# Two-layer graph network with edge attention and layer normalisation

A Trainium2 kernel in raw Bass, and a series of changes to it. Each change is traced through the code, then its result is given.

The kernel takes 50,000 node rows of width 256 and 196 edge tiles of 128 lanes, in 28 groups of seven tiles. In the first layer the sync engine loads node blocks and edge lines and stores node blocks, Pool gathers source and destination rows by index, the tensor engine sums and projects the source rows, and the scalar and vector engines drain PSUM, build selectors and normalise. Attention logits, segmented scans and an exponential follow, and the second layer reuses the row buffers before Pool scatters its rows into `out`. Many buffers have two halves chosen by s, the parity of the group. Semaphores that count groups, tiles or 16 per DMA order the engines and the halves.

## The inputs

The reference program's inputs, by name, type and shape:

~~~text
x: float32 [50000, 256]
src: int32 [25000]
dst: int32 [25000]
edge_attr_64: float32 [25000, 64]
L0_gnn_W: float32 [256, 256]
L0_gnn_b: float32 [256]
L1_gnn_W: float32 [256, 256]
L1_gnn_A: float32 [1, 576]
~~~

## The kernel

This version passes the check below. Parts that the changes do not touch are left out, as marked.

~~~python
from contextlib import ExitStack
import numpy as np
import concourse.bass as bass
from concourse import mybir
F32 = mybir.dt.float32
BF16 = mybir.dt.bfloat16
I32 = mybir.dt.int32
ALU = mybir.AluOpType
ACT = mybir.ActivationFunctionType
P = 128
N, D, E, DE = 50000, 256, 25000, 64
HALVES = D // P
GT = 7
TILES = 196
GROUPS = TILES // GT
GE = GT * P
EPAD = TILES * P
HT = TILES // 2
RB = 14
BLOCK = P * RB
LAST_BLOCK = N - BLOCK
EPS = 1e-5
ALPHA = 0.2
BIG = 1e37
PAD_DST = 65535
FAR = 65536
CODE = P + 1
assert BLOCK * (GROUPS - 1) < N <= BLOCK * GROUPS and GROUPS % 2 == 0 and TILES == GROUPS * GT
DMA = 16
def gnn_kernel(nc, x, src_lane, src_line, dst_line, dst_lane, dst_next_lane, dst_carry_lane,
               dst_rows, dst_prev_rows, dst_next_rows, dst_up_rows, dst_up_next_rows, code_step,
               attr_t, w0_t, w1_t, w1, b0, att, out):
    table = nc.dram_tensor("row_table", (N + EPAD, D), F32).ap()
    by_edge = nc.dram_tensor("rows_by_edge", (GROUPS, P, GT * D), F32).ap()
# ... lines 35 to 41 left out
    def block_of(blocks, whole, g):
        if isinstance(g, int) and g == GROUPS - 1:
            return whole[LAST_BLOCK:N, :].rearrange("(p r) d -> p (r d)", r=RB)
        return blocks[g]
    ctx = ExitStack()
    with ctx:
        def sb(name, shape, dt=F32):
            return ctx.enter_context(nc.sbuf_tensor(name, shape, dt))
        def ps(name, shape, dt=F32):
            return ctx.enter_context(nc.psum_tensor(name, shape, dt))
        def sem(name):
            return ctx.enter_context(nc.semaphore(name))
        def pair(name):
            return [sem(f"{name}{s}") for s in range(2)]
# ... lines 56 to 64 left out
        att_edge = sb("att_edge", [DE, 1])
        src_idx = sb("src_idx", [P, TILES], I32)
        rep_idx = sb("rep_idx", [P, TILES], I32)
        row_idx = sb("row_idx", [P, TILES], I32)
        dst_l = sb("dst_l", [P, TILES], I32)
# ... lines 70 to 88 left out
        scrap = sb("scrap", [P, GT, D], BF16)
        idx_now = sb("idx_now", [P, 2, 2, GT], I32)
        e_stats = sb("e_stats", [P, GT, 6])
        e_twice = sb("e_twice", [P, GT])
# ... lines 93 to 105 left out
        XB = RB * D
# ... lines 107 to 120 left out
        def view(parts, *shape):
            n = int(np.prod(shape))
            a = arena[0:parts, taken[0]:taken[0] + n]
            taken[0] += n
            if len(shape) == 2:
                a = a.rearrange("p (a b) -> p a b", a=shape[0])
            return a
        def rows(parts=HT):
            return view(parts, 2, P)
# ... lines 130 to 138 left out
        l_next, l_src = (view(P, TILES).bitcast(I32) for _ in range(2))
        w1_nat = view(P, HALVES, D)
        w1_sb = view(P, HALVES, D)
        dst_float = view(P, TILES)
        attr_sb = view(DE, 2, GE)
        att_wide = view(P, 4, P)
        ps_t = ps("ps_t", [P, 2, 512])
        ps_y = ps("ps_y", [P, 2, 512])
        ps_d = ps("ps_d", [P, 3, 512])
        ps_m = ps("ps_m", [P, 512])
        loaded = sem("loaded")
        consts_ready = sem("consts_ready")
        dve_step = sem("dve_step")
        wide_ready = sem("wide_ready")
        u_ready = sem("u_ready")
        tails_ready = sem("tails_ready")
        tails_row = sem("tails_row")
        chain_ready = sem("chain_ready")
        chain_cols = sem("chain_cols")
        flip_ready = sem("flip_ready")
        flipped = sem("flipped")
        exp_ready = sem("exp_ready")
        exp_done = sem("exp_done")
        setup_done = sem("setup_done")
        gathers_open = sem("gathers_open")
        x_loaded = pair("x_loaded")
        one_stored = pair("one_stored")
        two_stored = pair("two_stored")
        x_shifted, n_stat, n_aggr, n_vars = sem("x_shifted"), sem("n_stat"), sem("n_aggr"), sem("n_vars")
        n_inv_ready, n_rstd_ready, n_bias_ready = sem("n_inv_ready"), sem("n_rstd_ready"), sem("n_bias_ready")
        x_normed = sem("x_normed")
        search_ready, match_done = sem("search_ready"), sem("match_done")
        row_loaded = pair("row_loaded")
        row_kept = pair("row_kept")
        row_staged, row_dotted, logit_done = sem("row_staged"), sem("row_dotted"), sem("logit_done")
        attr_loaded = pair("attr_loaded")
        attr_done = sem("attr_done")
        class Layer:
            def __init__(self, tag):
                self.line_loaded = pair(tag + "_line_loaded")
                self.src_loaded = pair(tag + "_src_loaded")
                self.dst_loaded = pair(tag + "_dst_loaded")
                self.stored = pair(tag + "_stored")
                self.select_ready = sem(tag + "_select_ready")
                self.t_ready = sem(tag + "_t_ready")
                self.t_copied = sem(tag + "_t_copied")
                self.y_ready = sem(tag + "_y_ready")
                self.y_copied = sem(tag + "_y_copied")
                self.y_used = sem(tag + "_y_used")
# ... lines 188 to 194 left out
                self.normed = sem(tag + "_normed")
                self.staged = sem(tag + "_staged")
        one, two = Layer("a"), Layer("b")
        block = ctx.enter_context(nc.Block())
        SETUP_LOADS = 15
        @block.sync
        def _(sp):
            for dst, src in (
# ... lines 203 to 206 left out
                (att_edge[:], att[2 * D:2 * D + DE].rearrange("(p c) -> p c", c=1)),
                (src_idx[:], src_lane), (dst_l[:], dst_lane), (carry_l[:], dst_carry_lane),
                (l_next, dst_next_lane), (a_dst, dst_rows), (a_prev, dst_prev_rows),
                (a_next, dst_next_rows), (a_up, dst_up_rows), (a_up_next, dst_up_next_rows),
                (code_sb, code_step),
            ):
                sp.dma_start(dst, src, allow_slow_non_contiguous=True).then_inc(loaded, DMA)
            sp.wait_ge(setup_done, 1)
            def load_line(ly, g, s, first, with_src):
                if not first:
                    sp.wait_ge(ly.select_ready, g - 1)
                sp.dma_start(dst_line_sb[:, s, :], dst_groups[g].partition_broadcast(P)).then_inc(ly.line_loaded[s], DMA)
                if with_src:
                    sp.dma_start(src_line_sb[:, s, :], src_groups[g].partition_broadcast(HT)).then_inc(ly.line_loaded[s], DMA)
            def load_x(g, s):
                sp.dma_start(x_in[:, s].rearrange("p r d -> p (r d)"), block_of(x_blocks, x, g)).then_inc(x_loaded[s], DMA)
            def store_x(g, s):
                sp.wait_ge(x_normed, g + 1)
                if isinstance(g, int) and g == GROUPS - 1:
                    sp.wait_ge(one_stored[1 - s], DMA * GROUPS // 2)
                    sp.wait_ge(two_stored[1 - s], DMA * GROUPS // 2)
                sp.dma_start(block_of(t_blocks, table[0:N, :], g), x_one[:, s].rearrange("p r d -> p (r d)")).then_inc(one_stored[s], DMA)
                sp.dma_start(block_of(o_blocks, out, g), x_two[:, s].rearrange("p r d -> p (r d)")).then_inc(two_stored[s], DMA)
            def store_rep(g, s):
                sp.wait_ge(one.normed, g + 1)
                sp.dma_start(rep_blocks[g], dst_rows_sb[:, s].rearrange("p k d -> p (k d)")).then_inc(one.stored[s], DMA)
            for g in range(2):
                load_x(g, g)
                load_line(one, g, g, True, True)
            store_x(0, 0)
            load_x(2, 0)
            load_line(one, 2, 0, False, True)
            with sp.Fori(0, (GROUPS - 4) // 2) as i:
                for s in (1, 0):
                    g = 2 * i + (3 if s else 4)
                    store_x(g - 2, s)
                    load_x(g, s)
                    load_line(one, g, s, False, True)
                    store_rep(g - 3, 1 - s)
            g = GROUPS - 1
            store_x(g - 2, 1)
            load_x(g, 1)
            load_line(one, g, 1, False, True)
            store_rep(g - 3, 0)
            store_x(g - 1, 0)
            store_rep(g - 2, 1)
            store_x(g, 1)
            store_rep(g - 1, 0)
            store_rep(g, 1)
            def load_attr(g, s):
                sp.dma_start(attr_sb[:, s, :], attr_groups[g]).then_inc(attr_loaded[s], DMA)
            def keep(g, s, it):
                sp.wait_ge(row_loaded[s], GT * DMA * (it + 1))
                sp.dma_start(by_edge[g], src_rows_sb[:, s].rearrange("p k d -> p (k d)")).then_inc(row_kept[s], DMA)
            for s in range(2):
                sp.wait_ge(one_stored[s], DMA * GROUPS // 2)
                sp.wait_ge(two_stored[s], DMA * GROUPS // 2)
            sp.dma_start(w1_sb, w1_t.rearrange("(h p) n -> p h n", p=P)).then_inc(loaded, DMA)
            load_attr(0, 0)
            load_attr(1, 1)
            with sp.Fori(0, GROUPS // 2 - 1) as i:
                for s in range(2):
                    keep(2 * i + s, s, i)
                    sp.wait_ge(attr_done, 2 * i + s + 1)
                    load_attr(2 * i + s + 2, s)
            for s in range(2):
                keep(GROUPS - 2 + s, s, GROUPS // 2 - 1)
            def load_two(g, s, it, first):
                load_line(two, g, s, first, False)
                if not first:
                    sp.wait_ge(two.t_ready, GT * (g - 1))
                sp.dma_start(src_rows_sb[:, s].rearrange("p k d -> p (k d)"), by_edge[g]).then_inc(two.src_loaded[s], DMA)
                if not first:
                    sp.wait_ge(two.stored[s], GT * DMA * it)
                sp.dma_start(dst_rows_sb[:, s].rearrange("p k d -> p (k d)"), rep_blocks[g]).then_inc(two.dst_loaded[s], DMA)
            for s in range(2):
                sp.wait_ge(row_kept[s], DMA * GROUPS // 2)
                sp.wait_ge(one.stored[s], DMA * GROUPS // 2)
            sp.wait_ge(row_dotted, GROUPS)
            for s in range(2):
                load_two(s, s, 0, True)
            with sp.Fori(1, GROUPS // 2) as i:
                for s in range(2):
                    load_two(2 * i + s, s, i, False)
        @block.gpsimd
        def _(pool):
            nc.gpsimd.memset(ident[:], 0.0).then_inc(consts_ready, 1)
            nc.gpsimd.memset(dst_rows_sb[:], 0.0).then_inc(consts_ready, 1)
            nc.gpsimd.memset(zeros_r, 0.0).then_inc(consts_ready, 1)
            nc.gpsimd.memset(ones_r, 1.0).then_inc(consts_ready, 1)
            nc.gpsimd.iota(lane_code[:], [[GT, P]], base=1, channel_multiplier=0,
                           allow_small_or_imprecise_dtypes=True).then_inc(consts_ready, 1)
            pool.wait_ge(consts_ready, 5)
            nc.gpsimd.affine_select(out=ident[:], in_=ident[:], compare_op=ALU.not_equal, fill=1.0,
                                    base=0, pattern=[[-1, P]], channel_multiplier=1).then_inc(consts_ready, 1)
            pool.wait_ge(setup_done, 1)
            def gather(dst, src, idx, k, bound, done_sem):
                pool.indirect_dma_start(
                    out=dst, out_offset=None, in_=src,
                    in_offset=bass.IndirectOffsetOnAxis(ap=idx[:, k:k + 1], axis=0),
                    bounds_check=bound, oob_is_err=False).then_inc(done_sem, DMA)
            def gather_one(g, s, it, first):
                if not first:
                    pool.wait_ge(one.src_loaded[s], GT * DMA * it)
                    pool.wait_ge(one.dst_loaded[s], GT * DMA * it)
                nc.gpsimd.tensor_copy(idx_now[:, s, 0, :], src_idx[:, bass.ds(g * GT, GT)]).then_inc(one.staged, 1)
                nc.gpsimd.tensor_copy(idx_now[:, s, 1, :], rep_idx[:, bass.ds(g * GT, GT)]).then_inc(one.staged, 1)
                if not first:
                    pool.wait_ge(one.t_ready, GT * (g - 1))
                pool.wait_ge(one.staged, 2 * g + 2)
                pool.sem_inc(gathers_open, 1)
                for k in range(GT):
                    gather(src_rows_sb[:, s, k, :], x, idx_now[:, s, 0], k, N - 1, one.src_loaded[s])
                if not first:
                    pool.wait_ge(one.stored[s], DMA * it)
                    pool.sem_inc(gathers_open, 1)
                for k in range(GT):
                    gather(dst_rows_sb[:, s, k, :], x, idx_now[:, s, 1], k, N - 1, one.dst_loaded[s])
            for s in range(2):
                gather_one(s, s, 0, True)
            with pool.Fori(1, GROUPS // 2) as i:
                for s in range(2):
                    gather_one(2 * i + s, s, i, False)
            for s in range(2):
                pool.wait_ge(one_stored[s], DMA * GROUPS // 2)
                pool.wait_ge(one.stored[s], DMA * GROUPS // 2)
            pool.wait_ge(match_done, GROUPS + 1)
            def gather_row(g, s, it, first):
                if not first:
                    pool.wait_ge(row_loaded[s], GT * DMA * it)
                nc.gpsimd.tensor_copy(idx_now[:, s, 0, :], row_idx[:, bass.ds(g * GT, GT)]).then_inc(row_staged, 1)
                if not first:
                    pool.wait_ge(row_kept[s], DMA * it)
                    pool.wait_ge(row_dotted, g - 1)
                pool.wait_ge(row_staged, g + 1)
                pool.sem_inc(gathers_open, 1)
                for k in range(GT):
                    gather(src_rows_sb[:, s, k, :], table, idx_now[:, s, 0], k, N + EPAD - 1, row_loaded[s])
            pool.wait_ge(one.t_ready, TILES)
            for s in range(2):
                pool.wait_ge(one.src_loaded[s], GT * DMA * GROUPS // 2)
                pool.wait_ge(one.dst_loaded[s], GT * DMA * GROUPS // 2)
            for s in range(2):
                gather_row(s, s, 0, True)
            with pool.Fori(1, GROUPS // 2) as i:
                for s in range(2):
                    gather_row(2 * i + s, s, i, False)
            for s in range(2):
                pool.wait_ge(two_stored[s], DMA * GROUPS // 2)
                pool.wait_ge(row_loaded[s], GT * DMA * GROUPS // 2)
            def scatter(g, s, it, first):
                if not first:
                    pool.wait_ge(two.stored[s], GT * DMA * it)
                nc.gpsimd.tensor_copy(idx_now[:, s, 1, :], rep_idx[:, bass.ds(g * GT, GT)]).then_inc(two.staged, 1)
                pool.wait_ge(two.staged, g + 1)
                pool.wait_ge(two.normed, g + 1)
                pool.sem_inc(gathers_open, 1)
                for k in range(GT):
                    pool.indirect_dma_start(
                        out=out, out_offset=bass.IndirectOffsetOnAxis(ap=idx_now[:, s, 1, k:k + 1], axis=0),
                        in_=dst_rows_sb[:, s, k, :], in_offset=None,
                        bounds_check=N - 1, oob_is_err=False).then_inc(two.stored[s], DMA)
            for s in range(2):
                scatter(s, s, 0, True)
            with pool.Fori(1, GROUPS // 2) as i:
                for s in range(2):
                    scatter(2 * i + s, s, i, False)
            for s in range(2):
                pool.wait_ge(two.stored[s], GT * DMA * GROUPS // 2)
        @block.tensor
        def _(pe):
# ... lines 378 to 383 left out
            def scan_turns(n, row, tail):
                pe.wait_ge(tails_ready, n + 1)
                for h in range(2):
                    last = nc.tensor.transpose(ps_m[0:1, h * HT:(h + 1) * HT], row[:, h, tail:tail + 1], ident[0:HT, 0:HT])
                last.then_inc(tails_row, 1)
                off = 0 if tail else 1
                pe.wait_ge(chain_ready, n + 1)
                for h in range(2):
                    last = nc.tensor.transpose(ps_m[0:HT, 256 + h:257 + h], chain_row[:, off + h * HT:off + (h + 1) * HT],
                                               ident[0:1, 0:1])
                last.then_inc(chain_cols, 1)
            def to_lanes(n, row):
                pe.wait_ge(flip_ready, n + 1)
                for h in range(2):
                    last = nc.tensor.transpose(ps_m[:, h * HT:(h + 1) * HT], row[:, h, :], ident[0:HT, 0:HT])
                last.then_inc(flipped, 1)
            def to_rows(n, lanes):
                pe.wait_ge(flip_ready, n + 1)
                for h in range(2):
                    last = nc.tensor.transpose(ps_m[0:HT, h * P:(h + 1) * P], lanes[:, h * HT:(h + 1) * HT], ident[:])
                last.then_inc(flipped, 1)
            def wholes_to_row(n):
                pe.wait_ge(flip_ready, n + 1)
                for j, (row, tail) in enumerate(((lead_f, P - 1), (lead_r, 0))):
                    for h in range(2):
                        last = nc.tensor.transpose(ps_m[0:1, j * TILES + h * HT:j * TILES + (h + 1) * HT],
                                                   row[:, h, tail:tail + 1], ident[0:HT, 0:HT])
                last.then_inc(flipped, 1)
# ... lines 412 to 414 left out
            def search(g, s, first):
                pe.wait_ge(one.select_ready, g + 1)
                if not first:
                    pe.wait_ge(match_done, g)
                for k in range(GT):
                    into = ps_d[:, k // 3, k % 3 * CODE:(k % 3 + 1) * CODE]
                    for n, (h, step) in enumerate(((0, step_hi), (0, step_lo), (1, step_hi), (1, step_lo))):
                        last = nc.tensor.matmul(into, below[:, h, s, k * P:(k + 1) * P], step[:, h, :],
                                                start=n == 0, stop=n == 3)
                last.then_inc(search_ready, 1)
            def add_up(ly, w, g, s, loads, it, first):
                pe.wait_ge(ly.select_ready, g + 1)
                pe.wait_ge(ly.src_loaded[s], loads * (it + 1))
                def sums(k):
                    slot = (GT * s + k) % 2
                    if not (first and k < 2):
                        pe.wait_ge(ly.t_copied, GT * g + k - 1)
                    for h in range(HALVES):
                        last = nc.tensor.matmul(ps_t[:, slot, h * P:(h + 1) * P], src_rows_sb[:, s, k, h * P:(h + 1) * P],
                                                same[:, s, k * P:(k + 1) * P], start=True, stop=True)
                    last.then_inc(ly.t_ready, 1)
                def project(k):
                    slot = (GT * s + k) % 2
                    very_first = first and k == 0
                    pe.wait_ge(ly.t_copied, GT * g + k + 1)
                    if not (first and k < 2):
                        pe.wait_ge(ly.y_copied, GT * g + k - 1)
                    for h in range(HALVES):
                        last = nc.tensor.matmul(ps_y[:, slot, 0:D], sums_t[:, slot, h * P:(h + 1) * P], w[:, h, :],
                                                start=h == 0, stop=very_first and h == HALVES - 1)
                    if not very_first:
                        pe.wait_ge(ly.y_copied, GT * g + k)
                        last = nc.tensor.matmul(ps_y[:, slot, 0:D], carries[:, s, k * P:(k + 1) * P],
                                                proj[:, (GT * s + k - 1) % (2 * GT), :], start=False, stop=True)
                    last.then_inc(ly.y_ready, 1)
                sums(0)
# ... lines 451 to 453 left out
                project(GT - 1)
            search(0, 0, True)
            add_up(one, w0_sb, 0, 0, GT * DMA, 0, True)
            search(1, 1, False)
            add_up(one, w0_sb, 1, 1, GT * DMA, 0, False)
            with pe.Fori(1, GROUPS // 2) as i:
                for s in range(2):
                    search(2 * i + s, s, False)
                    add_up(one, w0_sb, 2 * i + s, s, GT * DMA, i, False)
            def attr_logits(g, s, it):
                pe.wait_ge(attr_loaded[s], DMA * (it + 1))
                if not isinstance(g, int):
                    pe.wait_ge(logit_done, g - 1)
                for k in range(GT):
                    last = nc.tensor.matmul(ps_d[:, s, k:k + 1], attr_sb[:, s, k * P:(k + 1) * P], att_edge[:],
                                            start=True, stop=True)
                last.then_inc(attr_done, 1)
            pe.wait_ge(match_done, GROUPS)
            for s in range(2):
                attr_logits(s, s, 0)
            with pe.Fori(1, GROUPS // 2) as i:
                for s in range(2):
                    attr_logits(2 * i + s, s, i)
# ... lines 477 to 482 left out
            scan_turns(4, r_f, P - 1)
            to_lanes(5, r_a)
            to_lanes(6, r_b)
            add_up(two, w1_sb, 0, 0, DMA, 0, True)
            add_up(two, w1_sb, 1, 1, DMA, 0, False)
            with pe.Fori(1, GROUPS // 2) as i:
                for s in range(2):
                    add_up(two, w1_sb, 2 * i + s, s, DMA, i, False)
        @block.scalar
        def _(act):
            def copy_sums(ly, g, s, k):
                slot = (GT * s + k) % 2
                act.wait_ge(ly.t_ready, GT * g + k + 1)
                nc.scalar.copy(sums_t[:, slot, :], ps_t[:, slot, 0:D]).then_inc(ly.t_copied, 1)
            def copy_proj(ly, g, s, k):
                act.wait_ge(ly.y_ready, GT * g + k + 1)
                nc.scalar.copy(proj[:, GT * s + k, :], ps_y[:, (GT * s + k) % 2, 0:D]).then_inc(ly.y_copied, 1)
            def copies(ly, g, s, k):
                copy_sums(ly, g, s, k)
                if k:
                    copy_proj(ly, g, s, k - 1)
                if k == GT - 1:
                    copy_proj(ly, g, s, k)
            def node_rstd(g):
                act.wait_ge(x_normed, g)
                act.wait_ge(n_inv_ready, g + 1)
                nc.scalar.activation(n_rstd[:], n_inv[:], ACT.Sqrt).then_inc(n_rstd_ready, 1)
            def node_norm(g, s, it, r):
                if r == 0:
                    act.wait_ge(n_bias_ready, g + 1)
                    act.wait_ge(one_stored[s], DMA * it)
                    act.wait_ge(two_stored[s], DMA * it)
                nc.scalar.activation(x_one[:, s, r, :], x_in[:, s, r, :], ACT.Identity,
                                     bias=n_bias[:, 0, r:r + 1], scale=n_rstd[:, 0, r:r + 1])
                last = nc.scalar.activation(x_two[:, s, r, :], x_in[:, s, r, :], ACT.Identity,
                                            bias=n_bias[:, 1, r:r + 1], scale=n_rstd[:, 1, r:r + 1])
                if r == RB - 1:
                    last.then_inc(x_normed, 1)
            def edge_rstd(ly, g):
                act.wait_ge(ly.normed, g)
                act.wait_ge(ly.inv_ready, g + 1)
                nc.scalar.activation(e_rstd[:], e_inv[:], ACT.Sqrt).then_inc(ly.rstd_ready, 1)
            def edge_norm(ly, g, s):
                act.wait_ge(ly.bias_ready, g + 1)
                for k in range(GT):
                    last = nc.scalar.activation(dst_rows_sb[:, s, k, :], proj[:, GT * s + k, :], ACT.Identity,
                                                bias=e_bias[:, k:k + 1], scale=e_rstd[:, k:k + 1])
                last.then_inc(ly.normed, 1)
            def turn_one(g, s, it, first=False, last=False):
                node_rstd(g)
                if not first:
                    edge_norm(one, g - 1, 1 - s)
                for k in range(GT):
                    node_norm(g, s, it, 2 * k)
                    node_norm(g, s, it, 2 * k + 1)
                    if not last:
                        copies(one, g + 1, 1 - s, k)
                edge_rstd(one, g)
            act.wait_ge(setup_done, 1)
            for k in range(GT):
                copies(one, 0, 0, k)
            turn_one(0, 0, 0, first=True)
            with act.Fori(0, GROUPS // 2 - 1) as i:
                turn_one(2 * i + 1, 1, i)
                turn_one(2 * i + 2, 0, i + 1)
            turn_one(GROUPS - 1, 1, GROUPS // 2 - 1, last=True)
            edge_norm(one, GROUPS - 1, 1)
            act.wait_ge(exp_ready, 1)
            nc.scalar.activation(r_e, r_e, ACT.Exp).then_inc(exp_done, 1)
            for s in range(2):
                act.wait_ge(one.stored[s], DMA * GROUPS // 2)
            def turn_two(g, s, first=False, last=False):
                if not first:
                    edge_norm(two, g - 1, 1 - s)
                if not last:
                    for k in range(GT):
                        copies(two, g + 1, 1 - s, k)
                edge_rstd(two, g)
            for k in range(GT):
                copies(two, 0, 0, k)
            turn_two(0, 0, first=True)
            with act.Fori(0, GROUPS // 2 - 1) as i:
                turn_two(2 * i + 1, 1)
                turn_two(2 * i + 2, 0)
            turn_two(GROUPS - 1, 1, last=True)
            edge_norm(two, GROUPS - 1, 1)
        @block.vector
        def _(dve):
            v = nc.vector
            steps = [0]
            def link(ins):
                steps[0] += 1
                ins.then_inc(dve_step, 1)
                dve.wait_ge(dve_step, steps[0])
            def link_all(instructions):
                for ins in instructions:
                    steps[0] += 1
                    ins.then_inc(dve_step, 1)
                dve.wait_ge(dve_step, steps[0])
            def seg_scan(n, vals, into, reverse, biggest):
                flags = (ban_r if reverse else ban_f) if biggest else (keep_r if reverse else keep_f)
# ... lines 584 to 586 left out
                op0, op1 = (ALU.add, ALU.max) if biggest else (ALU.mult, ALU.add)
                way = slice(None, None, -1) if reverse else slice(None)
                for h in range(2):
                    last = v.tensor_tensor_scan(into[:, h, way], flags[:, h, way], vals[:, h, way], start, op0, op1)
# ... lines 591 to 599 left out
            def copy_wholes(n):
                dve.wait_ge(flipped, n + 1)
                for j in range(2):
                    v.tensor_copy(whole[:, j, :], ps_m[0:1, j * TILES:(j + 1) * TILES])
                link_all(v.tensor_scalar(whole[:, 2 + j, :], ps_m[0:1, j * TILES:(j + 1) * TILES], 1.0, BIG,
                                         ALU.subtract, ALU.mult) for j in range(2))
            dve.wait_ge(loaded, SETUP_LOADS * DMA)
            dve.wait_ge(consts_ready, 6)
            link_all((
                v.tensor_scalar(relu_b0[:], b0_all[:], 0.0, None, ALU.max),
                v.tensor_tensor(keep_f, a_dst, a_prev, ALU.is_equal),
                v.tensor_tensor(keep_r, a_dst, a_next, ALU.is_equal),
                v.tensor_tensor(rep_l[:], dst_l[:], l_next, ALU.not_equal),
                v.tensor_scalar(src_next1[:], src_idx[:], 1.0, None, ALU.add),
                v.tensor_copy(tile_first[:], a_dst[:, :, 0]),
                v.tensor_scalar(r_b, a_dst, 1.0, None, ALU.add),
                v.tensor_scalar(r_c, a_up, 1.0, None, ALU.add),
                v.tensor_tensor(r_d, a_dst, a_next, ALU.not_equal),
                v.tensor_tensor(r_e, a_up, a_up_next, ALU.not_equal),
            ))
            v.tensor_copy(att_wide, att_cols[:].unsqueeze(2).to_broadcast([P, 4, P])).then_inc(wide_ready, 1)
            link_all(v.tensor_tensor_scan(into[:, h, way], keep[:, h, way], zeros_r[:, h, :], 1.0, ALU.mult, ALU.add)
                     for into, keep, way in ((lead_f, keep_f, slice(None)), (lead_r, keep_r, slice(None, None, -1)))
                     for h in range(2))
            v.memset(l_b, 0.0).then_inc(flip_ready, 1)
# ... lines 625 to 635 left out
            ))
            link(v.tensor_tensor(rep_idx[:], l_a, dst_l[:], ALU.add))
            copy_wholes(0)
            seg_scan(0, ones_r, r_a, 0, 0)
# ... lines 640 to 646 left out
            def cols(a, g):
                return a[:, bass.ds(g * GT, GT)]
            def col(a, g, k):
                return a[:, bass.ds(g * GT + k, 1)]
            def equal_lines(into, g, s, lanes):
                return v.tensor_tensor(into[:, s, :].rearrange("p (k e) -> p k e", k=GT),
                                       dst_line_sb[:, s, :].rearrange("p (k e) -> p k e", k=GT),
                                       cols(lanes, g).unsqueeze(2).to_broadcast([P, GT, P]), ALU.is_equal)
            def selectors(g, s, it, first=False):
                dve.wait_ge(one.line_loaded[s], 2 * DMA * (it + 1))
                if not first:
                    dve.wait_ge(one.y_ready, GT * (g - 1))
                    dve.wait_ge(search_ready, g - 1)
                equal_lines(same, g, s, dst_l)
                equal_lines(carries, g, s, carry_l)
                for h in range(2):
                    last = v.tensor_scalar(below[:, h, s, :], src_line_sb[:, s, :], tile_first[:, h:h + 1], None, ALU.is_ge)
                last.then_inc(one.select_ready, 1)
            def aggregate(stats, twice, gap, sq, part, stat, aggr, g):
                dve.wait_ge(stat, g + 1)
                v.tensor_tensor(twice[:], stats[:, :, 1], stats[:, :, 4], ALU.add)
                v.tensor_tensor(sq[:], stats[:, :, 2], stats[:, :, 5], ALU.add)
                v.tensor_tensor(gap[:], stats[:, :, 1], stats[:, :, 4], ALU.subtract).then_inc(aggr, 1)
                dve.wait_ge(aggr, 3 * g + 1)
                v.scalar_tensor_tensor(gap[:], gap[:], 0.25, gap[:], ALU.mult, ALU.mult).then_inc(aggr, 1)
                dve.wait_ge(aggr, 3 * g + 2)
                v.scalar_tensor_tensor(part[:], sq[:], 1.0 / D, gap[:], ALU.mult, ALU.add).then_inc(aggr, 1)
                dve.wait_ge(aggr, 3 * g + 3)
            def node_stats(g, s, it):
# ... lines 676 to 682 left out
                aggregate(n_stats, n_twice, n_gap, n_sq, n_part, n_stat, n_aggr, g)
                v.tensor_scalar(n_var[:, 0, :], n_part[:], EPS, None, ALU.add)
                v.tensor_scalar(n_var[:, 1, :], n_part[:], 1.0 + EPS, EPS * EPS, ALU.mult, ALU.add).then_inc(n_vars, 1)
                dve.wait_ge(n_vars, g + 1)
                v.reciprocal(n_inv[:], n_var[:]).then_inc(n_inv_ready, 1)
            def node_bias(g):
                dve.wait_ge(n_rstd_ready, g + 1)
                v.scalar_tensor_tensor(n_bias[:], n_twice[:].unsqueeze(1).to_broadcast([P, 2, RB]), -0.5, n_rstd[:],
                                       ALU.mult, ALU.mult).then_inc(n_bias_ready, 1)
            def finish_stats(ly, g, s):
                for k in range(GT):
                    last = v.bn_stats(e_stats[:, k, :], proj[:, s * GT + k, :])
                last.then_inc(ly.stat, 1)
                aggregate(e_stats, e_twice, e_gap, e_sq, e_part, ly.stat, ly.aggr, g)
                v.tensor_scalar(e_var[:], e_part[:], EPS, None, ALU.add).then_inc(ly.vars, 1)
                dve.wait_ge(ly.vars, g + 1)
                v.reciprocal(e_inv[:], e_var[:]).then_inc(ly.inv_ready, 1)
            def finish_bias(ly, g):
                dve.wait_ge(ly.rstd_ready, g + 1)
                v.scalar_tensor_tensor(e_bias[:], e_twice[:], -0.5, e_rstd[:], ALU.mult, ALU.mult).then_inc(ly.bias_ready, 1)
            def finish_one(g, s, it, last_group=False):
                dve.wait_ge(one.y_copied, GT * (g + 1))
                if not last_group:
                    dve.wait_ge(one.y_ready, GT * (g + 1) + 1)
                for k in range(GT):
# ... lines 708 to 710 left out
                last.then_inc(one.y_used, 1)
                dve.wait_ge(one.dst_loaded[s], GT * DMA * (it + 1))
                dve.wait_ge(one.y_used, g + 1)
                for k in range(GT):
# ... lines 715 to 722 left out
            def score_one(g):
                dve.wait_ge(one.rstd_ready, g + 1)
                v.tensor_tensor(e_tmp[:], e_dot[:, 0, :], e_rstd[:], ALU.mult)
                finish_bias(one, g)
                dve.wait_ge(one.bias_ready, g + 1)
                v.scalar_tensor_tensor(cols(dst_score, g), e_bias[:], u_sum[:], e_tmp[:], ALU.mult, ALU.add)
            def match(g):
                dve.wait_ge(search_ready, g + 1)
                for k in range(GT):
                    at = k % 3 * CODE
                    v.scalar_tensor_tensor(scrap[:, k, 0:P], ps_d[:, k // 3, at:at + P], col(src_next1, g, k), lane_code[:],
                                           ALU.is_equal, ALU.mult, accum_out=col(match_l, g, k))
                v.tensor_copy(code_l[:, bass.ds(g * GT, 6)].rearrange("p (a b) -> p a b", b=3),
                              ps_d[:, 0:2, 0:3 * CODE].rearrange("p a (b c) -> p a b c", c=CODE)[:, :, :, P])
                v.tensor_copy(col(code_l, g, 6), ps_d[:, 2, P:P + 1]).then_inc(match_done, 1)
            def turn_one(g, s, it, first=False, last=False):
                node_stats(g, s, it)
                if not first:
                    score_one(g - 1)
                if not last:
                    selectors(g + 1, 1 - s, it + 1 if s else it)
                node_bias(g)
                finish_one(g, s, it, last)
                if not last:
                    match(g + 1)
# ... lines 748 to 757 left out
            link(v.tensor_tensor(per_total[:], per_total[:], weight_l[:], ALU.mult))
            v.tensor_tensor(row_idx[:], per_total[:], src_idx[:], ALU.add).then_inc(match_done, 1)
            score_one(GROUPS - 1)
            def dots(g, s, it, first):
                dve.wait_ge(row_loaded[s], GT * DMA * (it + 1))
                if not first:
                    dve.wait_ge(logit_done, g)
                for k in range(GT):
                    last = v.tensor_tensor_reduce(out=scrap[:, k, :], in0=src_rows_sb[:, s, k, :], in1=u_src[:], scale=1.0,
                                                  scalar=0.0, op0=ALU.mult, op1=ALU.add, accum_out=e_dot[:, s, k:k + 1])
                last.then_inc(row_dotted, 1)
                dve.wait_ge(row_dotted, g + 1)
                dve.wait_ge(attr_done, g + 1)
                v.tensor_tensor(cols(logit_l, g), e_dot[:, s, :], ps_d[:, s, 0:GT], ALU.add).then_inc(logit_done, 1)
# ... lines 772 to 786 left out
            def rows_of_ps():
                return ps_m[0:HT, 0:2 * P].rearrange("p (h e) -> p h e", h=2)
# ... lines 789 to 809 left out
            link(v.reciprocal(per_total[:], per_total[:]))
            def selectors_two(g, s, it, first=False):
                dve.wait_ge(two.line_loaded[s], DMA * (it + 1))
                if not first:
                    dve.wait_ge(two.y_ready, GT * (g - 1))
                for k in range(GT):
                    v.tensor_scalar(same[:, s, k * P:(k + 1) * P], dst_line_sb[:, s, k * P:(k + 1) * P],
                                    col(dst_float, g, k), col(weight_l, g, k), ALU.is_equal, ALU.mult)
                equal_lines(carries, g, s, carry_l).then_inc(two.select_ready, 1)
            def finish_two(g, s, it, last_group=False):
                dve.wait_ge(two.y_copied, GT * (g + 1))
                if not last_group:
                    dve.wait_ge(two.y_ready, GT * (g + 1) + 1)
                dve.wait_ge(two.dst_loaded[s], DMA * (it + 1))
                for k in range(GT):
                    row = proj[:, s * GT + k, :]
                    last = v.scalar_tensor_tensor(row, row, col(per_total, g, k), dst_rows_sb[:, s, k, :],
                                                  ALU.mult, ALU.add)
                last.then_inc(two.summed, 1)
                dve.wait_ge(two.summed, g + 1)
                finish_stats(two, g, s)
            def turn_two(g, s, it, first=False, last=False):
                if not first:
                    finish_bias(two, g - 1)
                if not last:
                    selectors_two(g + 1, 1 - s, it + 1 if s else it)
                finish_two(g, s, it, last)
# ... lines 837 to 843 left out
def kernel(x, src, dst, edge_attr_64, L0_gnn_W, L0_gnn_b, L1_gnn_W, L1_gnn_A):
    import concourse.bacc as bacc
    from concourse.bass_utils import run_bass_kernel_spmd
    def padded(a, before, after):
        return np.concatenate([np.asarray(before, np.int32),
                               np.asarray(a, np.int32), np.asarray(after, np.int32)])
    def lanes(line):
        return np.ascontiguousarray(line.reshape(TILES, P).T)
    def rows(line):
        return np.ascontiguousarray(line.reshape(2, HT, P).transpose(1, 0, 2))
# ... lines 854 to 877 left out
    args = [nc.dram_tensor(name, a.shape, mybir.dt.from_np(a.dtype), kind="ExternalInput").ap()
            for name, a in arrays.items()]
    out = nc.dram_tensor("out", (N, D), F32, kind="ExternalOutput").ap()
# ... lines 881 to 884 left out
~~~

## The check

Each version is built for the chip and then run in the instruction-level simulator with its race detector on. The run must end, and the outputs must be finite and agree with the reference within bounds. A version can fail by a data race (a PSUM bank conflict among them), a semaphore race, a deadlock, NaN or inf, wrong values, a read of memory that it has not written, or a refusal by the build. The simulator fills memory that was never written with NaN and refuses most reads of bytes that still belong to an earlier tile.

## Change 1, to the kernel above

~~~diff
--- before.py
+++ after.py
@@ -504,7 +504,6 @@
                 if k == GT - 1:
                     copy_proj(ly, g, s, k)
             def node_rstd(g):
-                act.wait_ge(x_normed, g)
                 act.wait_ge(n_inv_ready, g + 1)
                 nc.scalar.activation(n_rstd[:], n_inv[:], ACT.Sqrt).then_inc(n_rstd_ready, 1)
             def node_norm(g, s, it, r):
~~~

The change removes the wait on `x_normed` that stood ahead of the `ACT.Sqrt` activation in `node_rstd`. Two things are to be checked: whether the write of `n_rstd` for one group comes after the `node_norm` activations of the group before have read it, and whether the write of `n_bias` in `node_bias`, released by `n_rstd_ready`, comes after those activations have read `n_bias`.

`n_rstd` is written by the Sqrt in `node_rstd(g)` and read as `scale` by the 28 activations of `node_norm` for group g - 1, all on the scalar engine. The Trainium skill's page on PSUM calls that queue strict FIFO. Between readers and writer stand `copies(one, g, ...)`, which only the last turn skips. The `copy_sums` of k = 6 stands behind r = 13 and raises `one.t_copied` to 7g + 7. `project(6)` waits for exactly that count before raising `one.y_ready` to 7g + 7, and `copy_proj` of k = 6 waits for it. The readers are done before the Sqrt is reached. `node_bias(g - 1)`, the other reader, had finished when `node_norm` passed `n_bias_ready`. Group 0 has no earlier reader.

`n_bias` is written by `node_bias(g)` after `dve.wait_ge(n_rstd_ready, g + 1)`. Each Sqrt of `node_rstd` adds one on completion, so the count g + 1 comes only from group g's Sqrt, which stands behind the same round trip. Group g - 1's activations have read `n_bias` by then.

Verdict: it passes the check.

Result: the version passed the check.

## Change 2, to the kernel above

~~~diff
--- before.py
+++ after.py
@@ -552,11 +552,11 @@
             for s in range(2):
                 act.wait_ge(one.stored[s], DMA * GROUPS // 2)
             def turn_two(g, s, first=False, last=False):
+                for k in range(GT):
+                    if not last:
+                        copies(two, g + 1, 1 - s, k)
                 if not first:
                     edge_norm(two, g - 1, 1 - s)
-                if not last:
-                    for k in range(GT):
-                        copies(two, g + 1, 1 - s, k)
                 edge_rstd(two, g)
             for k in range(GT):
                 copies(two, 0, 0, k)
~~~

In the scalar engine's `turn_two`, the change places the `copies` of group g + 1 ahead of `edge_norm` of group g - 1. Two things are to be checked: whether those `copies` can finish without `two.normed` having counted group g - 1, and whether the `proj` slots of half `1 - s` hold group g - 1's rows until `edge_norm` has read them.

The `copies` of group g + 1 wait for `two.t_ready` and `two.y_ready`, which need that group's selectors and source rows. `load_two` issues the source rows ahead of its own wait on `two.stored[s]`. The `load_two` before it waits for the scatter of g - 2, normalised one turn earlier. `selectors_two(g + 1, ...)` follows `finish_bias(two, g - 1)`, fed by the `edge_rstd` of the turn before. The copies finish without group g - 1's count.

`copy_proj` writes `proj[:, GT * s + k, :]`, and `edge_norm` reads the same index. In `turn_two(1, 1)` the copies put group 2 into slots 0 to 6, and then `edge_norm(two, 0, 0)` reads those slots. `project(6)` waits for `two.y_copied` at 20, so slots 0 to 5 are complete before the last `copy_proj` starts. Nothing ahead of the read waits for that last write, slot 6: `edge_norm` waits only for `two.bias_ready` at 1, fed by the previous turn. The Trainium skill's VectorE page says AWS's compiler treats a same-engine read-after-write as needing a semaphore, and no wait here covers the last write, so the read of slot 6 races. That group 0's rows are overwritten is a second fault, visible only in later values.

Verdict: it fails with a data race.

Result: the version failed with a data race.

~~~text
RaceCondition: Single-core race (core 0)
READ(proj) without proper synchronization with prior op WRITE(proj) which is Activation instruction #1472, but this READ is only synchronized with Activation instructions through #1471.
Prior Instruction I-2130 : ACT TensorCopy wait:S[b_y_ready]>=R[Activation_tmp_2123] out=[dt.float32@proj_set+1536:[[3584, 128], [1, 256]]] in=[dt.float32@ps_y_set:[[1024, 128], [1, 256]]]  update:S[b_y_copied]++1
Current Instruction I-2140 : ACT Activation out=[dt.float32@dst_rows_sb_set+1536:[[3584, 128], [1, 256]]] in=[dt.float32@proj_set+1536:[[3584, 128], [1, 256]], dt.float32@e_bias_set+6:[[7, 128], [1, 1]], dt.float32@e_rstd_set+6:[[7, 128], [1, 1]], 0] func=ActivationFunctionType.Identity  update:S[b_normed]++1
~~~

## Change 3, to the kernel above

~~~diff
--- before.py
+++ after.py
@@ -160,6 +160,7 @@
         exp_ready = sem("exp_ready")
         exp_done = sem("exp_done")
         setup_done = sem("setup_done")
+        src_staged = sem("src_staged")
         gathers_open = sem("gathers_open")
         x_loaded = pair("x_loaded")
         one_stored = pair("one_stored")
@@ -239,19 +240,19 @@
             with sp.Fori(0, (GROUPS - 4) // 2) as i:
                 for s in (1, 0):
                     g = 2 * i + (3 if s else 4)
+                    store_rep(g - 3, 1 - s)
                     store_x(g - 2, s)
                     load_x(g, s)
                     load_line(one, g, s, False, True)
-                    store_rep(g - 3, 1 - s)
             g = GROUPS - 1
+            store_rep(g - 3, 0)
             store_x(g - 2, 1)
             load_x(g, 1)
             load_line(one, g, 1, False, True)
-            store_rep(g - 3, 0)
+            store_rep(g - 2, 1)
             store_x(g - 1, 0)
-            store_rep(g - 2, 1)
+            store_rep(g - 1, 0)
             store_x(g, 1)
-            store_rep(g - 1, 0)
             store_rep(g, 1)
             def load_attr(g, s):
                 sp.dma_start(attr_sb[:, s, :], attr_groups[g]).then_inc(attr_loaded[s], DMA)
@@ -305,28 +306,40 @@
                     out=dst, out_offset=None, in_=src,
                     in_offset=bass.IndirectOffsetOnAxis(ap=idx[:, k:k + 1], axis=0),
                     bounds_check=bound, oob_is_err=False).then_inc(done_sem, DMA)
-            def gather_one(g, s, it, first):
-                if not first:
+            def gather_src(g, s, it):
+                if it is not None:
                     pool.wait_ge(one.src_loaded[s], GT * DMA * it)
+                nc.gpsimd.tensor_copy(idx_now[:, s, 0, :], src_idx[:, bass.ds(g * GT, GT)]).then_inc(src_staged, 1)
+                if it is not None:
+                    pool.wait_ge(one.t_ready, GT * (g - 1))
+                pool.wait_ge(src_staged, g + 1)
+                pool.sem_inc(gathers_open, 1)
+                for k in range(GT):
+                    gather(src_rows_sb[:, s, k, :], x, idx_now[:, s, 0], k, N - 1, one.src_loaded[s])
+            def gather_dst(g, s, it):
+                if it is not None:
                     pool.wait_ge(one.dst_loaded[s], GT * DMA * it)
-                nc.gpsimd.tensor_copy(idx_now[:, s, 0, :], src_idx[:, bass.ds(g * GT, GT)]).then_inc(one.staged, 1)
                 nc.gpsimd.tensor_copy(idx_now[:, s, 1, :], rep_idx[:, bass.ds(g * GT, GT)]).then_inc(one.staged, 1)
-                if not first:
-                    pool.wait_ge(one.t_ready, GT * (g - 1))
-                pool.wait_ge(one.staged, 2 * g + 2)
+                if it is not None:
+                    pool.wait_ge(one.stored[s], DMA * it)
+                pool.wait_ge(one.staged, g + 1)
                 pool.sem_inc(gathers_open, 1)
                 for k in range(GT):
-                    gather(src_rows_sb[:, s, k, :], x, idx_now[:, s, 0], k, N - 1, one.src_loaded[s])
-                if not first:
-                    pool.wait_ge(one.stored[s], DMA * it)
-                    pool.sem_inc(gathers_open, 1)
-                for k in range(GT):
                     gather(dst_rows_sb[:, s, k, :], x, idx_now[:, s, 1], k, N - 1, one.dst_loaded[s])
-            for s in range(2):
-                gather_one(s, s, 0, True)
-            with pool.Fori(1, GROUPS // 2) as i:
-                for s in range(2):
-                    gather_one(2 * i + s, s, i, False)
+            gather_src(0, 0, None)
+            gather_src(1, 1, None)
+            gather_dst(0, 0, None)
+            gather_src(2, 0, 1)
+            gather_dst(1, 1, None)
+            with pool.Fori(1, GROUPS // 2 - 1) as i:
+                gather_src(2 * i + 1, 1, i)
+                gather_dst(2 * i, 0, i)
+                gather_src(2 * i + 2, 0, i + 1)
+                gather_dst(2 * i + 1, 1, i)
+            last = GROUPS // 2 - 1
+            gather_src(2 * last + 1, 1, last)
+            gather_dst(2 * last, 0, last)
+            gather_dst(2 * last + 1, 1, last)
             for s in range(2):
                 pool.wait_ge(one_stored[s], DMA * GROUPS // 2)
                 pool.wait_ge(one.stored[s], DMA * GROUPS // 2)
~~~

The change splits `gather_one` into `gather_src` and `gather_dst`, issues each source gather one group ahead, and moves each `store_rep` but the last ahead of a `store_x`. Two things are to be checked: whether the waits on `one.t_ready` and `one.normed` can be met without work queued behind them, and whether `src_staged` and `one.staged` at g + 1 each cover the `idx_now` copy that the gathers read.

Pool's order is `gather_src` of g - 1, `gather_dst` of g - 2, `gather_src` of g, `gather_dst` of g - 1. `one.t_ready` at `GT * (g - 1)` asks for the sums of g - 2. Their source rows were requested two source calls back, and the scalar engine drains them in turn g - 3, behind `edge_norm` of g - 4, whose destination gathers are already issued. `store_rep(g - 3, ...)` waits for `one.normed` at g - 2, raised in turn g - 2 ahead of that turn's `node_norm`. The x block and lines of g - 2 came in an earlier sync step, and the destination rows of g - 3 need the store of g - 5 and, ahead of them on Pool, the sums of g - 4. In the tail, `gather_dst` of 26 needs 13 stores, the last being group 24's, issued first.

`gather_src` runs for 0 to 27 in order and adds one to `src_staged` each time, so g + 1 covers group g's copy. `gather_dst` does the same with `one.staged`. Each copy first waits for 112 per earlier group of its half, seven gathers of 16, so no gather still reads the indices it replaces.

Verdict: it passes the check.

Result: the version passed the check.
